# A change to a kernel

A Trainium2 kernel in Tile for eight cores. Each change is traced through the code before it is run; then its result is given, and at the end why.

## The reference

~~~python
import numpy as np
import jax
import jax.numpy as jnp
def _softmax(x, axis=-1):
    return jax.nn.softmax(x, axis=axis)
def _gelu(x):
    return jax.nn.gelu(x, approximate=True)
def _silu(x):
    return jax.nn.silu(x)
def _sigmoid(x):
    return jax.nn.sigmoid(x)
def _layernorm(x, axis=-1, eps=1e-05):
    m = jnp.mean(x, axis=axis, keepdims=True)
    v = jnp.var(x, axis=axis, keepdims=True)
    return (x - m) / jnp.sqrt(v + eps)
def _scatter_add(tgt, idx, src, axis=0):
    return tgt.at[idx].add(src)
def _segment_sum(src, seg, n):
    return jax.ops.segment_sum(src, seg, n)
kernel_name = 'mk_rec_standalone_d1_rec_r8_6adf0b'
def setup_float32(seed: int=0):
    np.random.seed(seed)
    _w = jnp.asarray
    def _rec_inputs():
        import jax
        import jax.numpy as jnp
        _rk = jax.random.key(0)
        r_x = -0.000611745 + 1.00059 * jax.random.normal(jax.random.fold_in(_rk, 1), (512, 39, 64), jnp.float32)
        return r_x
    r_x = _rec_inputs()
    def _L0_rec_setup():
        import jax, jax.numpy as jnp
        import numpy as np
        B, M, D = (1024, 39, 64)
        H1, H2 = (128, 128)
        def _cin_forward(x, Ws):
            x0 = x
            h = x
            outs = []
            for W in Ws:
                h = jnp.einsum('bid,bjd,ijh->bhd', x0, h, W)
                outs.append(h)
            out = jnp.concatenate(outs, axis=1)
            return out.sum(axis=-1)
        key = jax.random.key(0)
        kx, k0, k1 = jax.random.split(key, 3)
        x = jax.random.normal(kx, (B, M, D), dtype=jnp.float32)
        W0 = jax.random.uniform(k0, (M, M, H1), minval=-0.05, maxval=0.05, dtype=jnp.float32)
        W1 = jax.random.uniform(k1, (M, H1, H2), minval=-0.05, maxval=0.05, dtype=jnp.float32)
        return {'x': x, 'W0': W0, 'W1': W1}
    _L0_rec_all = _L0_rec_setup()
    _L0_rec_in = {k: v for k, v in _L0_rec_all.items() if k in ('W0', 'W1')}
    del _L0_rec_all
    return {'r_x': r_x, 'L0_rec_W0': _L0_rec_in['W0'], 'L0_rec_W1': _L0_rec_in['W1']}
def reference_float32(r_x, L0_rec_W0, L0_rec_W1):
    import jax
    import jax.numpy as jnp
    def _L0_rec_ref(x, W0, W1):
        import jax, jax.numpy as jnp
        import numpy as np
        B, M, D = (1024, 39, 64)
        H1, H2 = (128, 128)
        def _cin_forward(x, Ws):
            x0 = x
            h = x
            outs = []
            for W in Ws:
                h = jnp.einsum('bid,bjd,ijh->bhd', x0, h, W)
                outs.append(h)
            out = jnp.concatenate(outs, axis=1)
            return out.sum(axis=-1)
        return _cin_forward(x, (W0, W1))
    y = _L0_rec_ref(r_x, L0_rec_W0, L0_rec_W1)
    return y
_drawn_inputs = setup_float32
def setup_float32(seed=0):
    import zlib
    import numpy as np
    out = dict(_drawn_inputs(seed))
    spreads = {}
    factors = {}
    for name, (base, spread) in spreads.items():
        noise = np.random.default_rng([zlib.crc32(name.encode()), seed]).standard_normal(out[name].shape)
        drawn = base * np.exp(spread * noise) if base else spread * noise
        out[name] = jnp.asarray(drawn.astype(out[name].dtype))
    for name, factor in factors.items():
        out[name] = (out[name] * factor).astype(out[name].dtype)
    return out
def setup_inputs():
    return {k: jnp.asarray(v).astype(jnp.bfloat16) for k, v in setup_float32(0).items()}
def reference(**inputs):
    out = reference_float32(**{k: v.astype(jnp.float32) for k, v in inputs.items()})
    return jax.tree.map(lambda v: v.astype(jnp.bfloat16), out)
~~~

## The kernel

This version passes the check below.

~~~python
import concourse.bass as bass
import concourse.tile as tile
from concourse import mybir
BF = mybir.dt.bfloat16
F32 = mybir.dt.float32
NB, M, D, H = 64, 39, 64, 128
XW = 60
NQ = 800
GT = 4
NG = 8
NS = 20
PRUN = 1.5
GLAG = 1.2
def input_shard_spec():
    return {"r_x": (("core_a", "core_b", "hbm"), None, None)}
def mkap(base, off, dims):
    return bass.AP(base.tensor, base.offset + off, [list(base.ap[0])] + [list(d) for d in dims])
def kernel(tc, ins, outs):
    nc = tc.nc
    x, w0, w1 = ins["r_x"], ins["L0_rec_W0"], ins["L0_rec_W1"]
    out = outs[0]
    ALU = mybir.AluOpType
    COPY = mybir.ActivationFunctionType.Copy
    with (
        tc.sbuf_pool(name="const", bufs=1) as cp,
        tc.sbuf_pool(name="pp", bufs=3) as pp,
        tc.sbuf_pool(name="tp", bufs=4) as tp,
        tc.psum_pool(name="pst", bufs=3) as pst,
        tc.psum_pool(name="psg", bufs=1) as psg,
        tc.psum_pool(name="pss", bufs=1) as pss,
    ):
        xi = cp.tile([M, NB, D], BF, name="xi")
        wa = cp.tile([M, M, H], BF, name="wa")
        wb = cp.tile([M, M, H], BF, name="wb")
        w1s = cp.tile([H, M, H], BF, name="w1s")
        def xdma(eng, lo, hi):
            eng.dma_start(out=xi[:, lo:hi, :], in_=x[lo:hi, :, :].rearrange("b i d -> i b d"))
        xdma(nc.sync, 0, 8)
        xdma(nc.scalar, 8, 16)
        nc.sync.dma_start(out=wb[:, :, :], in_=w0[:, :, :])
        nc.scalar.dma_start(out=wa[:, 0:16, :], in_=w0[0:16, :, :].rearrange("a b h -> b a h"))
        xdma(nc.sync, 16, 32)
        nc.scalar.dma_start(out=wa[:, 16:39, :], in_=w0[16:39, :, :].rearrange("a b h -> b a h"))
        xdma(nc.sync, 32, 64)
        nc.sync.dma_start(out=w1s[:, :, :], in_=w1[:, :, :].rearrange("i j h -> j i h"))
        ident = cp.tile([128, 128], BF, name="ident")
        nc.gpsimd.memset(ident[:], 1.0)
        nc.gpsimd.affine_select(out=ident[:], in_=ident[:], pattern=[[1, 128]], compare_op=ALU.is_equal, fill=0.0, base=0, channel_multiplier=-1)
        sel = cp.tile([M, 58], BF, name="sel")
        nc.gpsimd.tensor_copy(sel[:, 0:19], ident[0:M, 20:39])
        nc.gpsimd.tensor_copy(sel[:, 19:58], ident[0:M, 0:M])
        xl = cp.tile([128, 32, XW], BF, name="xl")
        nc.vector.memset(xl[:, :, 58:60], 1.0)
        wq = cp.tile([128, NQ], BF, name="wq")
        nc.gpsimd.memset(wq[:, 640:800], 0.0)
        CS = [0, 128, 256, 384, 512, 640, 672]
        ws = cp.tile([128, 7, H], BF, name="ws")
        nc.gpsimd.memset(ws[:, 6, :], 0.0)
        gsb = cp.tile([128, NB, 40], BF, name="gsb")
        def evac(eng, dst, src):
            if eng == "act":
                nc.scalar.activation(dst, src, COPY)
            else:
                nc.vector.tensor_copy(dst, src)
        def evc(n):
            return {"act": (61 + n) / 1200.0 + 0.02, "dve": (62 + n) / 960.0 + 0.02}
        tasks = []
        class Task:
            def __init__(self, name, engs, prio, deps, emit, at=0.0, takes=None, frees=()):
                self.name, self.engs, self.prio, self.deps, self.emit = name, engs, prio, [d for d in deps if d], emit
                self.at, self.takes, self.frees, self.end, self.eng = at, takes, frees, None, None
                tasks.append(self)
        st = {}
        SEM = 0.12
        xev = {}
        for k, (t0, n, at) in enumerate(((0, 4, 11.1), (4, 4, 11.4), (8, 8, 13.8), (16, 8, 15.8), (24, 8, 15.8))):
            def mm(eng, t0=t0, n=n, k=k):
                ps = pss.tile([128, 8, 64], F32, name="ps_s")
                st["x", k] = ps
                for j in range(n):
                    t = t0 + j
                    nc.tensor.matmul(ps[:, j, 0:58], lhsT=xi[:, 2 * t:2 * t + 2, :].rearrange("p b d -> p (b d)"), rhs=sel[:, :], start=True, stop=True)
            def ev(eng, t0=t0, n=n, k=k):
                evac(eng, xl[:, t0:t0 + n, 0:58], st["x", k][:, 0:n, 0:58])
            g = t0 // 4
            m = Task(f"xm{k}", {"pe": 0.05 * n}, g - 1.0, [], mm, at=at, takes="pss")
            e = Task(f"xe{k}", evc(58 * n), g - 1.0, [m], ev, frees=("pss",))
            for t in range(t0, t0 + n):
                xev[t // 4] = e
        wadd = []
        for c in range(5):
            ni = 8 if c < 4 else 7
            def mm(eng, c=c, ni=ni, o=0):
                if o == 0:
                    st["w", c] = psg.tile([128, 8, 64], F32, name="ps_g")
                for il in range(ni):
                    i = 8 * c + il
                    for src in (wb, wa):
                        nc.tensor.matmul(st["w", c][:, il, 0:58], lhsT=src[:, i, :], rhs=sel[:, :], start=src is wb, stop=src is wa)
            def ev(eng, c=c, ni=ni):
                ps = st["w", c]
                dst, o = wq[:], 19 + 8 * c
                d1, s1 = mkap(dst, c * 160 + 8, [[8, NS - 1], [1, ni]]), mkap(ps[:, 0, :], o - 1, [[-1, NS - 1], [65, ni]])
                d0, s0 = mkap(dst, c * 160, [[1, ni]]), mkap(ps[:, 0, :], o, [[65, ni]])
                evac(eng, d1, s1)
                if eng == "act":
                    nc.scalar.activation(d0, s0, COPY, scale=0.5)
                else:
                    nc.vector.tensor_scalar_mul(d0, s0, 0.5)
            m = Task(f"wm{c}", {"pe": 0.1 * ni}, -3, [], mm, at=13.3 if c < 2 else 14.9, takes="psg")
            wadd.append(Task(f"we{c}", {"act": 0.27, "dve": 0.32}, -3, [m], ev, frees=("psg",)))
        def wtm(eng):
            st["wt"] = pss.tile([128, 7, 128], BF, name="ps_s")
            for c in range(7):
                nc.tensor.transpose(st["wt"][:, c, :], wq[:, CS[c]:CS[c] + 128], ident[:, :])
        def wse(eng):
            evac(eng, ws[:, 0:6, :], st["wt"][:, 0:6, :])
            evac(eng, ws[96:128, 6, :], st["wt"][96:128, 6, :])
        wt = Task("wt", {"pe": 0.5}, -3, wadd, wtm, takes="pss")
        wsv = Task("wsv", {"act": 0.86, "dve": 1.1}, -3, [wt], wse, frees=("pss",))
        BATCH = {0: 1, 1: 1, 2: 2, 4: 2, 6: 2}
        pt = {}
        npend = {}
        for g0, n in BATCH.items():
            for k in range(5):
                def pr(eng, g0=g0, n=n, k=k):
                    if k == 0:
                        st["P", g0] = pp.tile([128, 8, NQ], BF, name="P")
                    xb = 19 + g0 * GT * XW + 8 * k
                    nc.vector.tensor_tensor(mkap(st["P", g0][:], 160 * k, [[NQ, n * GT], [8, NS], [1, 8]]),
                                            mkap(xl[:], xb, [[XW, n * GT], [0, NS], [1, 8]]),
                                            mkap(xl[:], xb, [[XW, n * GT], [-1, NS], [1, 8]]), ALU.mult)
                prev = pt.get((g0, k - 1))
                pt[g0, k] = Task(f"p{g0}.{k}", {"dve": (66 + n * GT * 80) / 960.0}, g0 - PRUN, [xev[g0], xev[g0 + n - 1], prev], pr,
                                 takes="pp" if k == 0 else None)
        gev = {}
        for g in range(NG):
            g0 = max(k for k in BATCH if k <= g)
            te = []
            for part, (a, b) in enumerate(((0, 3), (3, 6), (6, 7))):
                pool = "pst"
                def tm(eng, g=g, g0=g0, a=a, b=b, part=part):
                    if part == 0:
                        st["T", g] = tp.tile([128, 7, 2, GT, 40], BF, name="T")
                    P = st["P", g0]
                    ps = pst.tile([128, 2, 512], F32, name="ps_t")
                    st["t", g, part] = ps
                    for t in range(GT):
                        for c in range(a, b):
                            for h in range(2):
                                o = (c - a) * 160 + t * 40
                                nc.tensor.matmul(ps[:, h, o:o + 40], lhsT=P[64 * h:64 * h + 64, (g - g0) * GT + t, CS[c]:CS[c] + 128],
                                                 rhs=xl[64 * h:64 * h + 64, g * GT + t, 19:59], start=True, stop=True)
                def tv(eng, g=g, a=a, b=b, part=part):
                    n = b - a
                    evac(eng, st["T", g][:, a:b, :, :, :].rearrange("p c h t i -> p h c (t i)"),
                         st["t", g, part][:, :, 0:160 * n].rearrange("p h (c f) -> p h c f", c=n))
                m = Task(f"T{g}.{part}", {"pe": (0.30 if part < 2 else 0.1)}, g + part * 0.01, [pt[g0, 2 if part == 0 else 4]] + [te[-1].deps[0] if te else None], tm,
                         takes=pool, frees=(("pp",) if part == 2 and (g == NG - 1 or g + 1 in BATCH) else ()))
                te.append(Task(f"te{g}.{part}", evc(320 * (b - a)), g + part * 0.01, [m], tv, frees=(pool,)))
            def gm(eng, g=g):
                T = st["T", g]
                ps = psg.tile([128, 2, GT, 40], F32, name="ps_g")
                st["G", g] = ps
                for c in range(7):
                    nc.tensor.matmul(ps[:, :, :, :].rearrange("p h t i -> p (h t i)"), lhsT=ws[:, c, :],
                                     rhs=T[:, c, :, :, :].rearrange("p h t i -> p (h t i)"), start=c == 0, stop=c == 6)
            def gv(eng, g=g):
                evac(eng, gsb[:, 8 * g:8 * g + 8, :].rearrange("p (t h) i -> p h t i", h=2), st["G", g][:, :, :, :])
            m = Task(f"G{g}", {"pe": 1.15}, g + GLAG, te + [wsv, gev.get(g - 1)], gm, takes="psg")
            gev[g] = Task(f"ge{g}", evc(320), g, [m], gv, frees=("psg",))
        caps = {"pst": 3, "psg": 1, "pss": 1, "pp": 3}
        freeq = {k: [0.0] * v for k, v in caps.items()}
        clock = {"pe": 10.9, "dve": 9.0, "act": 11.0, "pool": 11.0}
        pending = list(tasks)
        order = []
        pemode = False
        while pending:
            best = None
            for t in pending:
                if any(d.end is None for d in t.deps):
                    continue
                if t.takes and not freeq[t.takes]:
                    continue
                for e, dur in t.engs.items():
                    r = max([t.at] + [d.end + (0.0 if d.eng == e else SEM) for d in t.deps])
                    if t.takes:
                        r = max(r, min(freeq[t.takes]) + SEM)
                    s0 = max(r, clock[e])
                    if e == "pe":
                        mode = t.name[0] == "T"
                        if mode != pemode:
                            dur += 0.11
                    key = (s0 if s0 > clock[e] else clock[e], t.prio, s0 + dur)
                    if best is None or key < best[0]:
                        best = (key, t, e, s0, dur)
            _, t, e, s0, dur = best
            if t.takes:
                freeq[t.takes].remove(min(freeq[t.takes]))
            t.end, t.eng = s0 + dur, e
            clock[e] = t.end
            for f in t.frees:
                freeq[f].append(t.end)
            pending.remove(t)
            if e == "pe":
                pemode = t.name[0] == "T"
            order.append(t)
            t.emit(e)
        ps2 = pss.tile([128, 64], F32, name="ps_s")
        for i in range(M):
            nc.tensor.matmul(ps2[:, :], lhsT=w1s[:, i, :], rhs=gsb[:, :, i], start=i == 0, stop=i == M - 1)
        o2 = cp.tile([128, 64], BF, name="o2")
        nc.vector.tensor_copy(o2[:], ps2[:, :])
        pso = pss.tile([64, 256], BF, name="ps_s")
        o1 = cp.tile([128, 64], BF, name="o1")
        nc.vector.tensor_copy(o1[:], gsb[:, :, 39])
        nc.tensor.transpose(pso[:, 0:128], o1[:], ident[:, :])
        nc.tensor.transpose(pso[:, 128:256], o2[:], ident[:, :])
        mine = cp.tile([64, 256], BF, name="mine")
        nc.vector.tensor_copy(mine[:], pso[:, :])
        every = cp.tile([64, 8, 256], BF, name="every")
        with tc.collective(replica_groups=[list(range(8))], shared_outs=[every[:]], sems=1) as cc:
            (recv,) = cc.sems
            cc.remote_dma_broadcast_einops(every[:], mine[:], remote_sem=recv, repeat="R p f -> S p R f")
            cc.wait_inc(recv, 16, acquire=[every[:]])
        nc.sync.dma_start(out=out[:, :].rearrange("(r p) f -> p r f", r=8), in_=every[:])
~~~

## The check

Each version is built for the chip and then run in the instruction-level simulator with its race detector on. The run must end, and the outputs must be finite and agree with the reference within bounds. A version can fail by a data race, a semaphore race, a deadlock, NaN or inf, wrong values, a read of memory that it has not written, or a refusal by the build. The simulator fills memory that was never written with NaN and refuses most reads of bytes that still belong to an earlier tile. Tile gives a tile its slot at its first write; tiles of one tag take their slots in the order in which the code first writes them, while other ready work may be reordered; a deadlock over slots is found when the kernel is built. The race detector takes semaphore waits and drains, with what follows from them, as order. Queue order serves between TensorE's matmuls and transposes, except in the row-tile case below; on another engine it does not order a compute instruction's write after an earlier compute instruction's read, whatever the distance. It also counts as data races, when nothing orders them, two engines on one PSUM bank and 32-partition quadrant, reads included; two matmuls from different row tiles of one tiling mode into one bank and quadrant; and two Pool instructions in which different Q7 cores both read or both write the same 16 partitions, the cores being counted from each operand's start partition. A wait on an engine's compute instruction covers its earlier compute instructions. Most reads of SBUF or PSUM bytes last written under another tensor's name are refused, padding included.

## Change 1, to the kernel above

~~~diff
--- before.py
+++ after.py
@@ -11,6 +11,7 @@
 NS = 20
 PRUN = 1.5
 GLAG = 1.2
+WARM = 18.0
 def input_shard_spec():
     return {"r_x": (("core_a", "core_b", "hbm"), None, None)}
 def mkap(base, off, dims):
@@ -36,11 +37,11 @@
         def xdma(eng, lo, hi):
             eng.dma_start(out=xi[:, lo:hi, :], in_=x[lo:hi, :, :].rearrange("b i d -> i b d"))
         xdma(nc.sync, 0, 8)
-        xdma(nc.scalar, 8, 16)
-        nc.sync.dma_start(out=wb[:, :, :], in_=w0[:, :, :])
-        nc.scalar.dma_start(out=wa[:, 0:16, :], in_=w0[0:16, :, :].rearrange("a b h -> b a h"))
+        nc.scalar.dma_start(out=wb[:, :, :], in_=w0[:, :, :])
+        xdma(nc.sync, 8, 16)
+        nc.scalar.dma_start(out=wa[:, 16:39, :], in_=w0[16:39, :, :].rearrange("a b h -> b a h"))
+        nc.sync.dma_start(out=wa[:, 0:16, :], in_=w0[0:16, :, :].rearrange("a b h -> b a h"))
         xdma(nc.sync, 16, 32)
-        nc.scalar.dma_start(out=wa[:, 16:39, :], in_=w0[16:39, :, :].rearrange("a b h -> b a h"))
         xdma(nc.sync, 32, 64)
         nc.sync.dma_start(out=w1s[:, :, :], in_=w1[:, :, :].rearrange("i j h -> j i h"))
         ident = cp.tile([128, 128], BF, name="ident")
@@ -49,6 +50,8 @@
         sel = cp.tile([M, 58], BF, name="sel")
         nc.gpsimd.tensor_copy(sel[:, 0:19], ident[0:M, 20:39])
         nc.gpsimd.tensor_copy(sel[:, 19:58], ident[0:M, 0:M])
+        dm = cp.tile([128, 512], BF, name="dm")
+        nc.vector.memset(dm[:].bitcast(mybir.dt.uint32), 0)
         xl = cp.tile([128, 32, XW], BF, name="xl")
         nc.vector.memset(xl[:, :, 58:60], 1.0)
         wq = cp.tile([128, NQ], BF, name="wq")
@@ -73,7 +76,7 @@
         st = {}
         SEM = 0.12
         xev = {}
-        for k, (t0, n, at) in enumerate(((0, 4, 11.1), (4, 4, 11.4), (8, 8, 13.8), (16, 8, 15.8), (24, 8, 15.8))):
+        for k, (t0, n, at) in enumerate(((0, 4, 11.1), (4, 4, 12.5), (8, 8, 15.2), (16, 8, 16.1), (24, 8, 16.1))):
             def mm(eng, t0=t0, n=n, k=k):
                 ps = pss.tile([128, 8, 64], F32, name="ps_s")
                 st["x", k] = ps
@@ -88,36 +91,50 @@
             for t in range(t0, t0 + n):
                 xev[t // 4] = e
         wadd = []
-        for c in range(5):
-            ni = 8 if c < 4 else 7
-            def mm(eng, c=c, ni=ni, o=0):
-                if o == 0:
-                    st["w", c] = psg.tile([128, 8, 64], F32, name="ps_g")
-                for il in range(ni):
-                    i = 8 * c + il
-                    for src in (wb, wa):
-                        nc.tensor.matmul(st["w", c][:, il, 0:58], lhsT=src[:, i, :], rhs=sel[:, :], start=src is wb, stop=src is wa)
-            def ev(eng, c=c, ni=ni):
-                ps = st["w", c]
-                dst, o = wq[:], 19 + 8 * c
-                d1, s1 = mkap(dst, c * 160 + 8, [[8, NS - 1], [1, ni]]), mkap(ps[:, 0, :], o - 1, [[-1, NS - 1], [65, ni]])
-                d0, s0 = mkap(dst, c * 160, [[1, ni]]), mkap(ps[:, 0, :], o, [[65, ni]])
-                evac(eng, d1, s1)
+        wjobs = (((0, 1), "pst"), ((2, 3), "pst"), ((4,), "pss"))
+        wm_b = []
+        for k, (cs, pool) in enumerate(wjobs):
+            def mb(eng, k=k, cs=cs, pool=pool):
+                ps = st["w", k] = pst.tile([128, 2, 512], F32, name="ps_t") if pool == "pst" else pss.tile([128, 1, 512], F32, name="ps_s")
+                for j, c in enumerate(cs):
+                    for il in range(8 if c < 4 else 7):
+                        nc.tensor.matmul(ps[:, j, 64 * il:64 * il + 58], lhsT=wb[:, 8 * c + il, :], rhs=sel[:, :], start=True, stop=False, skip_group_check=True)
+            def ma(eng, k=k, cs=cs):
+                ps = st["w", k]
+                for j, c in enumerate(cs):
+                    for il in range(8 if c < 4 else 7):
+                        nc.tensor.matmul(ps[:, j, 64 * il:64 * il + 58], lhsT=wa[:, 8 * c + il, :], rhs=sel[:, :], start=False, stop=True, skip_group_check=True)
+            def ev(eng, k=k, cs=cs):
+                ps, n, c0 = st["w", k], len(cs), cs[0]
+                ni = 8 if c0 < 4 else 7
+                o = 19 + 8 * c0
+                evac(eng, mkap(wq[:], c0 * 160 + 8, [[160, n], [8, NS - 1], [1, ni]]), mkap(ps[:, 0, :], o - 1, [[520, n], [-1, NS - 1], [65, ni]]))
+                d0, s0 = mkap(wq[:], c0 * 160, [[160, n], [1, ni]]), mkap(ps[:, 0, :], o, [[520, n], [65, ni]])
                 if eng == "act":
                     nc.scalar.activation(d0, s0, COPY, scale=0.5)
                 else:
                     nc.vector.tensor_scalar_mul(d0, s0, 0.5)
-            m = Task(f"wm{c}", {"pe": 0.1 * ni}, -3, [], mm, at=13.3 if c < 2 else 14.9, takes="psg")
-            wadd.append(Task(f"we{c}", {"act": 0.27, "dve": 0.32}, -3, [m], ev, frees=("psg",)))
-        def wtm(eng):
-            st["wt"] = pss.tile([128, 7, 128], BF, name="ps_s")
-            for c in range(7):
-                nc.tensor.transpose(st["wt"][:, c, :], wq[:, CS[c]:CS[c] + 128], ident[:, :])
-        def wse(eng):
-            evac(eng, ws[:, 0:6, :], st["wt"][:, 0:6, :])
-            evac(eng, ws[96:128, 6, :], st["wt"][96:128, 6, :])
-        wt = Task("wt", {"pe": 0.5}, -3, wadd, wtm, takes="pss")
-        wsv = Task("wsv", {"act": 0.86, "dve": 1.1}, -3, [wt], wse, frees=("pss",))
+            n = len(cs)
+            m1 = Task(f"wb{k}", {"pe": 0.25 * n}, -3, [], mb, at=12.7, takes=pool)
+            m2 = Task(f"wa{k}", {"pe": 0.25 * n}, -3, [m1], ma, at=13.6 if k == 0 else 15.0)
+            c1, c2 = evc(152 * n), evc(8 * n)
+            wadd.append(Task(f"we{k}", {e: c1[e] + c2[e] for e in c1}, -3, [m2], ev, frees=(pool,)))
+        wt, wsv = [], []
+        for k, (a, b) in enumerate(((0, 4), (4, 7))):
+            def wtm(eng, k=k, a=a, b=b):
+                ps = st["wt", k] = pst.tile([128, 2, 512], F32, name="ps_t")[:, 0, 0:256].bitcast(BF).rearrange("p (c h) -> p c h", c=4) if k == 0 else pss.tile([128, 4, 128], BF, name="ps_s")
+                for c in range(a, b):
+                    nc.tensor.transpose(ps[:, c - a, :], wq[:, CS[c]:CS[c] + 128], ident[:, :])
+            def wse(eng, k=k, a=a, b=b):
+                ps = st["wt", k]
+                if k == 0:
+                    evac(eng, ws[:, 0:4, :], ps[:, 0:4, :])
+                else:
+                    evac(eng, ws[:, 4:6, :], ps[:, 0:2, :])
+                    evac(eng, ws[96:128, 6, :], ps[96:128, 2, :])
+            pool = "pst" if k == 0 else "pss"
+            m = Task(f"wt{k}", {"pe": 0.1 * (b - a)}, -3, wadd, wtm, takes=pool)
+            wsv.append(Task(f"wv{k}", evc(512), -3, [m], wse, frees=(pool,)))
         BATCH = {0: 1, 1: 1, 2: 2, 4: 2, 6: 2}
         pt = {}
         npend = {}
@@ -160,52 +177,61 @@
                 te.append(Task(f"te{g}.{part}", evc(320 * (b - a)), g + part * 0.01, [m], tv, frees=(pool,)))
             def gm(eng, g=g):
                 T = st["T", g]
-                ps = psg.tile([128, 2, GT, 40], F32, name="ps_g")
+                ps = psg.tile([128, 512], F32, name="ps_g")[:, 0:320].rearrange("p (h t i) -> p h t i", h=2, t=GT)
                 st["G", g] = ps
                 for c in range(7):
                     nc.tensor.matmul(ps[:, :, :, :].rearrange("p h t i -> p (h t i)"), lhsT=ws[:, c, :],
                                      rhs=T[:, c, :, :, :].rearrange("p h t i -> p (h t i)"), start=c == 0, stop=c == 6)
             def gv(eng, g=g):
                 evac(eng, gsb[:, 8 * g:8 * g + 8, :].rearrange("p (t h) i -> p h t i", h=2), st["G", g][:, :, :, :])
-            m = Task(f"G{g}", {"pe": 1.15}, g + GLAG, te + [wsv, gev.get(g - 1)], gm, takes="psg")
+            m = Task(f"G{g}", {"pe": 1.15}, g + GLAG, te + wsv + [gev.get(g - 1)], gm, takes="psg")
             gev[g] = Task(f"ge{g}", evc(320), g, [m], gv, frees=("psg",))
         caps = {"pst": 3, "psg": 1, "pss": 1, "pp": 3}
         freeq = {k: [0.0] * v for k, v in caps.items()}
-        clock = {"pe": 10.9, "dve": 9.0, "act": 11.0, "pool": 11.0}
+        clock = {"pe": 9.4, "dve": 9.0, "act": 11.4, "pool": 11.0}
         pending = list(tasks)
         order = []
         pemode = False
-        while pending:
-            best = None
-            for t in pending:
-                if any(d.end is None for d in t.deps):
-                    continue
-                if t.takes and not freeq[t.takes]:
-                    continue
-                for e, dur in t.engs.items():
-                    r = max([t.at] + [d.end + (0.0 if d.eng == e else SEM) for d in t.deps])
-                    if t.takes:
-                        r = max(r, min(freeq[t.takes]) + SEM)
-                    s0 = max(r, clock[e])
-                    if e == "pe":
-                        mode = t.name[0] == "T"
-                        if mode != pemode:
-                            dur += 0.11
-                    key = (s0 if s0 > clock[e] else clock[e], t.prio, s0 + dur)
-                    if best is None or key < best[0]:
-                        best = (key, t, e, s0, dur)
-            _, t, e, s0, dur = best
-            if t.takes:
-                freeq[t.takes].remove(min(freeq[t.takes]))
-            t.end, t.eng = s0 + dur, e
-            clock[e] = t.end
-            for f in t.frees:
-                freeq[f].append(t.end)
-            pending.remove(t)
-            if e == "pe":
-                pemode = t.name[0] == "T"
-            order.append(t)
-            t.emit(e)
+        scr = psg.tile([128, 512], F32, name="ps_g")
+        with tc.manual_schedule():
+            while pending:
+                best = None
+                for t in pending:
+                    if any(d.end is None for d in t.deps):
+                        continue
+                    if t.takes and not freeq[t.takes]:
+                        continue
+                    for e, dur in t.engs.items():
+                        r = max([t.at] + [d.end + (0.0 if d.eng == e else SEM) for d in t.deps])
+                        if t.takes:
+                            r = max(r, min(freeq[t.takes]) + SEM)
+                        s0 = max(r, clock[e])
+                        if e == "pe":
+                            mode = t.name[0] == "T"
+                            if mode != pemode:
+                                dur += 0.11
+                        key = (s0 if s0 > clock[e] else clock[e], t.prio, s0 + dur)
+                        if best is None or key < best[0]:
+                            best = (key, t, e, s0, dur)
+                _, t, e, s0, dur = best
+                if e == "pe" and clock["pe"] < WARM:
+                    gap = s0 - clock["pe"]
+                    while gap > 0.15:
+                        n = min(512, int((gap + 0.05) * 1200) // 64 * 64)
+                        nc.tensor.matmul(scr[:, 0:n], lhsT=dm[:, 0:128], rhs=dm[:, 0:n], start=True, stop=True)
+                        gap -= n / 1200
+                        pemode = False
+                if t.takes:
+                    freeq[t.takes].remove(min(freeq[t.takes]))
+                t.end, t.eng = s0 + dur, e
+                clock[e] = t.end
+                for f in t.frees:
+                    freeq[f].append(t.end)
+                pending.remove(t)
+                if e == "pe":
+                    pemode = t.name[0] == "T"
+                order.append(t)
+                t.emit(e)
         ps2 = pss.tile([128, 64], F32, name="ps_s")
         for i in range(M):
             nc.tensor.matmul(ps2[:, :], lhsT=w1s[:, i, :], rhs=gsb[:, :, i], start=i == 0, stop=i == M - 1)
~~~

### Trace

1. The diff, hunk by hunk.
- `WARM = 18.0`: a constant for the filler gate.
- DMA order: the same five regions of `xi`, `wb` and `wa` are loaded, on other queues and in another order.
- `dm`: a new SBUF tile [128,512] BF, zeroed by a VectorE memset as uint32.
- `xm` start estimates change.
- The W0 fold uses `wjobs`: chunks (0,1) and (2,3) in `ps_t` tiles [128,2,512], chunk 4 in a `ps_s` tile [128,1,512]. All `wb` matmuls of a job come first, then all `wa` matmuls, with `skip_group_check=True`.
- The weight transpose is split into `wt0` (a `ps_t` slot, bitcast) and `wt1` (`ps_s`).
- `gm` takes its view out of a [128,512] `ps_g` tile; its deps are `te + wsv + [gev.get(g - 1)]`.
- Clocks change, `scr` is added on `ps_g`, the loop runs under `tc.manual_schedule()`, and filler matmuls write `scr`.

2. DMA order. Regions are `xi` 0:8, 8:16, 16:32, 32:64; `wb` whole; `wa` 0:16 and 16:39. All bytes are still covered and no two DMAs overlap. The readers carry tile dependencies on these writes, and the `at` numbers only shape the order. Closed.

3. `dm` is 1024 bytes per partition. The bitcast gives [128,256] uint32, 4-byte words, so all 512 bf16 are zero. Fillers read `dm[:, 0:128]` and `dm[:, 0:n]` with n <= 512. The bytes are written before they are read. Closed.

4. PSUM space. `pst` is 3 slots of 4096 bytes = 6 banks, `psg` 1 bank (2048 bytes), `pss` 1 bank ([128,1,512] F32 = 2048). The sum is 8 banks. It fits.

5. Could `scr` deadlock with the G tiles? `scr` and the G tiles share the single `ps_g` slot, so a filler emitted after G0's first write would close a cycle. The list scheduler by hand:
- xm0 starts at 11.1; the gap from 9.4 is 1.7, so fillers of n=512 four times.
- xm1 starts at 12.5; gap 1.2: 512, 512, 448.
- wb0 12.7-13.2, wb1 -13.7, wb2 -13.95 (shorter end than wa0), wa0 -14.45, T0.0 -14.86.
- wa2 starts at 15.0: gap 0.14, no filler. Ends 15.36. wa1 -15.86, T0.1 -16.27, T0.2 -16.37, xm2 -16.88, wt0 -17.28, T1.0 -17.69, wt1 -18.10.

G0 needs `wv1`, which follows wt1, so G0 starts after 18.1, when `clock["pe"] < WARM` is false. Every filler precedes G0. `scr` is first written before xm0, ahead of the G tiles. Closed by those numbers.

6. Could the fixed order deadlock on other slots? `freeq` lets a task take `pst`, `pss`, `psg` or `pp` only after the freeing task was emitted. `tp` (4 slots) is not modelled: te4.0 would have to be emitted before G0 reads T0. G{g} has priority g+1.2 against g+2 for T{g+2}, and T4 needs the batch-4 products, which come long after G0 is ready. Closed.

7. The fold's matmuls. For job 0, j=0 (chunk 0), the tile is [128,2,512] F32, so `ps[:, 0, :]` is exactly one 2 KiB bank and j=1 the next. `mb` issues, for il = 0..7:
`matmul(ps[:, j, 64 * il:64 * il + 58], lhsT=wb[...], start=True, stop=False, skip_group_check=True)`.
`ma` then issues the same columns with `start=False, stop=True`. Does the wa product add to the wb product in each column?

The Trainium skill's PSUM page says a matmul with `first_mm` clears the written bits of the whole 2 KiB bank over the quadrants written, not only its own columns, and that a later matmul without it adds where the bit is set and overwrites where it is clear. The output covers 128 partitions (`lhsT` is [39,128]), so all four quadrants are hit.
- il=0, start: bits clear, then columns 0..57 set.
- il=1, start: bank cleared, columns 64..121 set; columns 0..57 clear, data kept.
- Middle, il=4: only 256..313 set.
- il=7: only 448..505 set.

Then `ma`: il=0 finds clear bits, so it overwrites wb's product and sets the bits. The same holds for il=1..6. il=7 alone finds set bits and adds.

8. Does anything rescue it? Between mb and ma for job 0 PE runs wb1 (other banks) and wb2 (another tile), which leave this bank's bits alone. Nothing re-sets the columns. For chunk 4, il 0..5 are overwritten and il=6 adds. The removed code issued `for src in (wb, wa)` inside il, so each pair finished before the next start cleared the bank; the new loop inverts that nesting. `skip_group_check=True` turns a check off and does not change the bits.

9. Effect. For i with il 0..6 of each full chunk, `wq` holds the folded W0[i,j] only from `wa`, and the `wb` half W0[j,i] is lost. Off-diagonal weights should be the sum of two independent uniforms in +-0.05; one is missing for 34 of 39 i values. The diagonal copy with `0.5` gives half the true weight. Both output halves come from `gsb`, so both are off at the scale of the signal. All stale data is overwritten with finite values, so no NaN.

10. The source patterns. `mkap(ps[:, 0, :], o - 1, [[520, n], [-1, 19], [65, ni]])`: 520 = 512 + 8 steps to the next bank with j shifted by 8. For chunk 0 the lowest column is 18-18 = 0. For chunk 4, o-1 = 50 and il=6 gives in-block column 56. For d0, 51+6 = 57. All lie within the 58 written columns. Closed.

11. Transposes. wt0: 256 F32 bitcast to 512 BF, 4 x 128, all written by c=0..3. wt1: c=4..6 at positions 0..2; the copies read 0:2 and `[96:128, 2]`. Even runs, aligned. `ws` 0:4, 4:6 and the lower part of 6 are filled as before. Closed.

12. `gm`: columns 0..319 of one bank, one group with start only at c=0, and the evacuation reads the same 320. Closed.

13. Weighing. Slots, space, fillers and patterns close. The fault in step 7 is certain on every schedule, since the mb loop itself clears the bits. The forecast is finite wrong outputs.

Verdict before the run: it gives wrong values (chance of passing: 4 in 100).

### Result

The version gave wrong values.

~~~text
AssertionError: relative error 6.033540e-01 > 2e-2
assert 0.6033539926289188 < 0.02
~~~

## Trying a fix

Step 7 of the trace found this fault. The relative error of 6.033540e-01 against 2e-2 fits the 34 of 39 columns blocks whose `wb` product is lost. A repair that keeps all `wb` matmuls ahead of `wa` can clear each bank once, at `il == 0`.

~~~diff
--- before.py
+++ after.py
@@ -99,5 +99,5 @@
                 for j, c in enumerate(cs):
                     for il in range(8 if c < 4 else 7):
-                        nc.tensor.matmul(ps[:, j, 64 * il:64 * il + 58], lhsT=wb[:, 8 * c + il, :], rhs=sel[:, :], start=True, stop=False, skip_group_check=True)
+                        nc.tensor.matmul(ps[:, j, 64 * il:64 * il + 58], lhsT=wb[:, 8 * c + il, :], rhs=sel[:, :], start=il == 0, stop=False, skip_group_check=True)
             def ma(eng, k=k, cs=cs):
                 ps = st["w", k]
~~~

Each `j` is one bank. Its first matmul clears the bits, the later `wb` matmuls find them clear on disjoint columns and overwrite, and every `wa` matmul then adds. Order, space and slots are unchanged. The remaining risk is a read check on a matmul without `start` in the reused `ps_s` slot, or a value fault in the new evacuation patterns that the large error hid; both look unlikely. Chance of passing: 93 in 100.

The patched version passed the check.

The pass confirms that the patch cures the fault with `wb` still issued wholly ahead of `wa`; it was not run on a chip. It adds no order and gives up nothing of the change. The doubts named in the forecast, the reused `ps_s` slot and the evacuation patterns, did not come true in the check. `skip_group_check=True` stays and changes no bits. The code shows no second place to mend.

## Why change 1 failed

The Trainium skill's PSUM page decides the case: a first matmul clears the written bits of its whole bank over the quadrants it writes, and the bits left set decide whether a later one adds or overwrites. Before the change each `wb` matmul was followed at once by its `wa` partner, so no other clear fell between them. The page reports this bit behaviour measured on trn2, so a chip would give wrong sums too (not run).

The trace in hindsight. The forecast was right; step 7 decided it, with step 8 closing the way out. Step 5's order "wb2 -13.95 (shorter end than wa0), wa0 -14.45" holds: at clock 13.7 both are ready with priority -3, and wb2 would end at 13.95 against 14.2 for wa0. Step 1 miscounts without effect: the loads of `xi`, `wb` and `wa` cover seven regions, as step 2 lists them, not five. The 34 of 39 in step 9 recounts as 4 x 7 + 6. The patched version keeps the slots, the fillers on `scr`, the bitcast transpose slot and the `520` step patterns, so its pass settles the doubts of steps 4, 5, 6, 10 and 11 for the check.

To carry over. When a change regroups matmuls so that several accumulation groups are open in one PSUM bank and quadrant, replay the written bits matmul by matmul: a `start=True` there is safe only while no open group has still to add, and a group opened without one needs columns of its own whose bits are clear or whose data is zero.
